# A change to a kernel

A Trainium2 kernel in Tile. Each change is traced through the code before it is run; then its result is given, and at the end why.

## The inputs

From the reference program:

~~~python
kernel_name = 'mk_xattn_ffn_d2_seqx_r2_418c9f'
~~~

The reference program's inputs, by name, type and shape:

~~~text
x: float32 [8, 100, 512]
ctx_1024: float32 [8, 722, 512]
L0_xattn_q_w: float32 [512, 512]
L0_xattn_q_b: float32 [512]
L0_xattn_k_w: float32 [512, 512]
L0_xattn_k_b: float32 [512]
L0_xattn_v_w: float32 [512, 512]
L0_xattn_v_b: float32 [512]
L0_xattn_o_w: float32 [512, 512]
L0_xattn_o_b: float32 [512]
L0_ffn_gamma: float32 [512]
L0_ffn_beta: float32 [512]
L0_ffn_Wg: float32 [8, 512]
L0_ffn_bg: float32 [8]
L0_ffn_W1: float32 [8, 2048, 512]
L0_ffn_b1: float32 [8, 2048]
L0_ffn_W2: float32 [8, 512, 2048]
L0_ffn_b2: float32 [8, 512]
L1_xattn_ln_g: float32 [512]
L1_xattn_ln_b: float32 [512]
L1_xattn_Wq: float32 [512, 1024]
L1_xattn_Wkv: float32 [512, 2048]
L1_xattn_Wm: float32 [512, 1024]
L1_xattn_Wo: float32 [1024, 512]
L1_xattn_bo: float32 [512]
L1_ffn_w_router: float32 [8, 512]
L1_ffn_w_gate: float32 [8, 1024, 512]
L1_ffn_w_up: float32 [8, 1024, 512]
L1_ffn_w_down: float32 [8, 512, 1024]
L1_ffn_ln_gamma: float32 [512]
L1_ffn_ln_beta: float32 [512]
~~~

## The kernel

This version passes the check below. Parts that the changes do not touch are left out, as marked.

~~~python
from contextlib import ExitStack
import concourse.bass as bass
import concourse.tile as tile
from concourse import mybir
from concourse.masks import make_causal_mask, make_identity
from concourse._compat import with_exitstack
F32 = mybir.dt.float32
AF = mybir.ActivationFunctionType
ALU = mybir.AluOpType
AX = mybir.AxisListType
P = 128
D = 512
DC = D // P
B, T, S = 8, 100, 722
NT = B * T
HALF = NT // 2
NTILE = -(-NT // P)
NE = 8
F0, F1 = 2048, 1024
H0, H1 = 32, 64
INNER = 1024
IC = INNER // P
NSC = -(-S // P)
SLAST = S - (NSC - 1) * P
NK = T + S
NKH = NK // 2
EPS = 1e-5
# ... lines 28 to 37 stand in the diff
        self.nc, self.pool, self.pieces, self.tiles = nc, pool, pieces, []
        self.limit = len(pieces)
    def load(self, n, behind=None):
        while len(self.tiles) < min(n, self.limit):
            t = self.pool.tile([P, 4, 512], F32, tag="w", name=f"w{len(self.tiles)}")
            piece = self.pieces[len(self.tiles)]
            if behind is not None:
                self.nc.gpsimd.tensor_copy(t[:1, 0, :1], behind)
            piece = piece() if callable(piece) else piece
            self.nc.sync.dma_start(out=t[:, :, : piece.shape[-1]], in_=piece)
            self.tiles.append(t)
    def get(self, k, ahead=7):
        self.load(k + 1 + ahead)
        return self.tiles[k]
@with_exitstack
def two_layers(ctx: ExitStack, tc: tile.TileContext, a: dict, out: bass.AP):
# ... lines 54 to 56 left out
    rows = [min(P, NT - i * P) for i in range(NTILE)]
    const = ctx.enter_context(tc.tile_pool(name="const", bufs=1))
    wpool = ctx.enter_context(tc.tile_pool(name="weights", bufs=8))
    small = ctx.enter_context(tc.tile_pool(name="small", bufs=2))
# ... lines 61 to 65 left out
    W_L0F = len(pieces)
    owner = [None, None]
# ... lines 68 to 74 left out
    W_L1F = len(pieces)
# ... lines 76 to 78 left out
    weights = Weights(nc, wpool, pieces)
    x = const.tile([P, NTILE, D], F32, name="x")
    nc.vector.memset(x[:, NTILE - 1, :], 0.0)
    for i0, i1 in ((0, 1), (1, 3), (3, NTILE - 1)):
# ... lines 83 to 92 left out
    rank = const.tile([P, NE], F32, name="rank")
    for e in range(NE):
        nc.vector.memset(rank[:, e : e + 1], float(NE - e))
    def param(name, shape, pool=const):
# ... lines 97 to 99 left out
    def moments(src, name):
        st = small.tile([P, 6], F32, tag="st", name=f"st_{name}")
        nc.vector.bn_stats(st, src)
        mv = small.tile([P, 2], F32, tag="mv", name=f"mv_{name}")
        nc.vector.bn_aggr(mv, st)
        return mv
    def factors(mv, tag, twice=False):
        r = small.tile([P, 1], F32, tag=f"r{tag}", name=f"r{tag}")
        if twice:
            nc.scalar.activation(r, mv[:, 1:], AF.Sqrt, bias=eps2, scale=1.0 + EPS)
        else:
            nc.scalar.activation(r, mv[:, 1:], AF.Sqrt, bias=eps)
        nc.vector.reciprocal(r, r)
        t = small.tile([P, 1], F32, tag=f"t{tag}", name=f"t{tag}")
        nc.vector.scalar_tensor_tensor(t, mv[:, :1], -1.0, r, ALU.mult, ALU.mult)
        return r, t
    def scaled(dst, src, r, t):
        nc.vector.tensor_scalar(dst, src, r, t, ALU.mult, ALU.add)
    def broadcast(name, shape, pool):
        t = pool.tile(shape, F32, name=f"p_{name}")
        nc.gpsimd.dma_start(out=t, in_=a[name].partition_broadcast(P))
        return t
    def to_columns(dst, src, t0, w, psum, gamma=None, beta=None, vector=False):
        ps = psum.tile([P, DC, P], F32, tag="tp", name="ps_tp")
        for dc in range(DC):
            nc.tensor.transpose(ps[:, dc, :w], src[:w, dc * P : (dc + 1) * P], ident[:w, :w])
        if gamma is None:
            nc.scalar.copy(dst[:, :, t0 : t0 + w], ps[:, :, :w])
            return
        for dc in range(DC):
            gain, shift = gamma[:, dc : dc + 1], beta[:, dc : dc + 1]
            if vector:
                nc.vector.tensor_scalar(dst[:, dc, t0 : t0 + w], ps[:, dc, :w], gain, shift, ALU.mult, ALU.add)
# ... lines 133 to 254 stand in the diff
        nc.gpsimd.tensor_copy(wide[:1, 0, 0, :1], behind[:1, :1])
        nc.vector.tensor_tensor(
            wide, hot.rearrange("p e s -> p s e").unsqueeze(2).to_broadcast(shape),
            src.unsqueeze(1).to_broadcast(shape), ALU.mult,
        )
# ... lines 260 to 288 stand in the diff
        yT = pool.tile([P, DC, CAP], F32, tag="yT", name="yT")
        for half in range(2):
            py = psum.tile([P, 2, CAP], F32, tag="y", name="ps_y")
            for k in range(2):
                dc = 2 * half + k
                for f in range(nf):
                    nc.tensor.matmul(
                        py[:, k, :n], ws[f // 4][:, f % 4, dc * P : (dc + 1) * P], h[:, f, :n],
                        start=f == 0, stop=f == nf - 1,
                    )
            for k in range(2):
                dc = 2 * half + k
                if bias is None:
                    nc.vector.tensor_copy(yT[:, dc, :n], py[:, k, :n])
# ... lines 303 to 309 stand in the diff
            for dc in range(DC):
# ... lines 311 to 318 stand in the diff
            weights.load(first + 8, raw[:1, 0, :1])
        for k, (e, r0, n, w1, w2) in enumerate(jobs):
            h = hidden(e, n, x, w1, lambda: done and send_back(*done))
            if k + 1 < len(jobs):
                x, raw = arrive(*jobs[k + 1][:3])
            if midway is not None and k == 4:
                midway(raw)
            done = e, r0, n, product(e, n, h, w2)
        send_back(*done)
    def rest(more, work, first, second, bufs):
        v = nc.values_load(more[:1, :1], min_val=0, max_val=1)
        with tc.If(v > 0), tc.tile_pool(name="rest", bufs=bufs) as rp:
# ... lines 331 to 334 left out
            work([
                (e, r0, min(CAP, NT - r0), lambda g, e=e: first(piece, e, g), lambda g, e=e: second(piece, e, g))
                for e in range(NE) for r0 in range(CAPS[e], NT, CAP)
            ])
    def columns_part(dst, xT, w, h, c, psum, evict):
        ps = psum.tile([P, 512], F32, tag="tp", name="ps_col")
        cols = slice(h * HALF, (h + 1) * HALF)
        for dc in range(DC):
            nc.tensor.matmul(
                ps[:, :HALF], w[c // 4][:, dc, (c % 4) * P : (c % 4 + 1) * P], xT[:, dc, cols],
                start=dc == 0, stop=dc == DC - 1,
            )
        evict(dst[:, c, cols], ps[:, :HALF])
    def context_columns(mT, ic, cb, w_m, psum, tag, halves=(0, 1)):
# ... lines 349 to 371 left out
    def project_early(b, cb, w_m, tiles, psum, tags, dma):
        for ic in EARLY[b]:
            mT, mv = tiles()
            for h in range(2):
                context_columns(mT, ic, cb, w_m, psum, tags[0], (h,))
                yield
            dma(out=kept_keys[KEPT[b, ic]], in_=mT)
            context_rows(mv, mT, psum, tags[1], nc.scalar.copy)
            moved(dma, mv, kept_values[KEPT[b, ic]], True)
            yield
    turned_x = ctx.enter_context(tc.tile_pool(name="turned_x", bufs=1))
    def columns_tile(name):
        return turned_x.tile([P, DC, NT], F32, tag="xT", name=name)
    f0 = ctx.enter_context(ExitStack())
    fp = f0.enter_context(tc.tile_pool(name="f0", bufs=1))
    with tc.tile_pool(name="a0", bufs=1) as ap, tc.tile_pool(name="a0w", bufs=3) as aw, tc.tile_pool(
        name="a0s", bufs=1, space=bass.MemoryType.PSUM
    ) as ps_s, tc.tile_pool(name="a0p", bufs=2, space=bass.MemoryType.PSUM) as ps:
        cT = ap.tile([P, DC, B, T], F32, tag="cT", name="cT")
        for dc, queue in enumerate((nc.sync, nc.sync, nc.gpsimd, nc.gpsimd)):
            queue.dma_start(out=cT[:, dc], in_=a["ctxT"][dc * P : (dc + 1) * P, :, :T])
        cTf = cT.rearrange("p c b t -> p c (b t)")
        w_k, w_q, w_v, w_o = (weights.get(k, 0) for k in range(4))
        q_b, k_b = param("q_b", [P, DC], ap), param("k_b", [P, DC], ap)
        v_b, o_b = broadcast("v_b", [P, D], ap), broadcast("o_b", [P, D], ap)
        gamma0, beta0 = param("gamma", [P, DC]), param("beta", [P, DC])
        wg0, bg0 = param("Wg", [P, DC, NE]), param("bg", [1, NE])
        b1 = param("b1", [P, NE, F0 // P])
        gamma1, beta1 = param("ln_g", [P, DC]), param("ln_b", [P, DC])
        wg1 = param("w_router", [P, DC, NE])
        nc.vector.tensor_scalar(q_b, q_b, H0**-0.5, None, ALU.mult)
        mask = ap.tile([T, T], F32, name="mask")
# ... lines 404 to 417 stand in the diff
        v = ap.tile([T, B, D], F32, tag="v", name="v0")
        def columns(c, part):
            dst, src, w, bias, scale = ((qT, xT, w_q, q_b, H0**-0.5), (kT, cTf, w_k, k_b, 1.0))[part // 2]
            columns_part(
                dst, src, [w], part % 2, c, ps,
                lambda o, i: nc.scalar.activation(o, i, AF.Identity, bias=bias[:, c : c + 1], scale=scale),
            )
        def values0(b):
            pv = ps.tile([T, D], F32, tag="tp", name="ps_v0")
            for dc in range(DC):
                nc.tensor.matmul(pv, cT[:, dc, b, :], w_v[:, dc, :], start=dc == 0, stop=dc == DC - 1)
            nc.vector.tensor_tensor(v[:, b, :], pv, v_b[:T], ALU.add)
        def weighed0(c, b):
            sc = ps_s.tile([T, 4, 512], F32, tag="sc", name="ps_sc0")
            cols = slice(b * T, (b + 1) * T)
            for j in range(4):
                r = slice(j * H0, (j + 1) * H0)
                nc.tensor.matmul(sc[:, j, :T], qT[r, c, cols], kT[r, c, cols], start=True, stop=True)
            pr = aw.tile([T, 4, T], F32, tag="pr", name="pr0")
            nc.vector.tensor_tensor(pr, sc[:, :, :T], mask.unsqueeze(1).to_broadcast([T, 4, T]), ALU.add)
            m = small.tile([T, 4], F32, tag="m0", name="m0")
            nc.vector.tensor_reduce(m, pr, AX.X, ALU.max, negate=True)
            s = small.tile([T, 4], F32, tag="s0", name="s0")
            for j in range(4):
                nc.scalar.activation(
                    pr[:, j, :], pr[:, j, :], AF.Exp, bias=m[:, j : j + 1], accum_out=s[:, j : j + 1]
                )
            nc.vector.reciprocal(s, s)
            wide = aw.tile([T, 4, H0], F32, tag="wide", name="wide0")
# ... lines 447 to 449 left out
            pt = ps.tile([T, 4, T], F32, tag="tp", name="ps_pt0")
# ... lines 451 to 455 left out
        def attended0(c, b, prT, wide):
            po = ps.tile([P, 2, T], F32, tag="av", name="ps_av0")
# ... lines 458 to 463 left out
            over = small.tile([P, T], F32, tag="over", name="over0")
# ... lines 465 to 468 left out
        for i in range(NTILE):
            xn = aw.tile([P, D], F32, tag="xn", name="xn0")
# ... lines 471 to 475 left out
        units = [(c, b) for c in range(DC) for b in range(B)]
        prs, prTs = {}, {}
        steps = project_early(
            0, weights.tiles[W_EARLY + 2 : W_L0F], weights.tiles[W_EARLY : W_EARLY + 2], lambda: (
                ap.tile([P, S], F32, tag="nil", name="mT0", bufs=2), aw.tile([P, NSC, P], F32, tag="xn", name="mv0")
            ), ps, ("tp", "av"), nc.sync.dma_start,
        )
        for n in range(len(units) + 2):
            if n >= len(units) - B:
                next(steps)
            if n < len(units):
                c, b = units[n]
# ... lines 488 to 492 left out
            if 0 <= n - 2:
                attended0(*units[n - 2], prTs.pop(n - 2), prs.pop(n - 2)[1])
            if 0 <= n - 1 < len(units):
                prTs[n - 1] = turned0(prs[n - 1][0])
        b2 = param("b2", [NE, D], ap)
        b2T = fp.tile([P, DC, NE], F32, name="b2T")
        pt = ps.tile([P, DC, NE], F32, tag="av", name="ps_b2T")
        for dc in range(DC):
            nc.tensor.transpose(pt[:, dc, :], b2[:, dc * P : (dc + 1) * P], ident[:NE, :NE])
        nc.vector.tensor_copy(b2T, pt)
        pt = ps.tile([1, NE], F32, tag="av", name="ps_bg")
        for dc in range(DC):
            nc.tensor.matmul(pt, beta0[:, dc : dc + 1], wg0[:, dc, :], start=dc == 0, stop=dc == DC - 1)
# ... lines 506 to 517 stand in the diff
                four = ps_s.tile([P, 4, 512], F32, tag="sc", name="ps_o0")
            po = four[:, i % 4, :]
            for c in range(DC):
                nc.tensor.matmul(po[:w], qT[:, c, t0 : t0 + w], w_o[:, c, :], start=c == 0, stop=c == DC - 1)
            nc.vector.tensor_tensor(x[:w, i, :], po[:w], x[:w, i, :], ALU.add)
            mv = moments(x[:, i, :], "f0")
            scaled(xl[:, i, :], x[:, i, :], *factors(mv, "b", twice=True))
            r, t = factors(mv, "a")
            nc.vector.tensor_scalar(r, r, 1.0, None, ALU.add)
# ... lines 527 to 551 stand in the diff
        nc.vector.reciprocal(s, s)
        nc.vector.tensor_tensor(m1, m1, s, ALU.mult)
        nc.vector.tensor_tensor(m2, m2, s, ALU.mult)
    with f0, tc.tile_pool(name="f0w", bufs=2) as fw, tc.tile_pool(
        name="f0p", bufs=2, space=bass.MemoryType.PSUM
    ) as ps:
        cb = fp.tile([P, 2, DC, S // 2], F32, tag="xl", name="cb1")
        def fetch_context(behind):
            for h in range(2):
                nc.gpsimd.tensor_copy(cb[:1, h, 0, :1], behind[:1, 0, :1])
                nc.gpsimd.dma_start(out=cb[:, h], in_=context(1, h))
        NF = F0 // P
        def hidden0(e, n, xg, w1, between):
            h = fw.tile([P, NF, CAP], F32, tag="h", name="h0", bufs=1)
            for g in range(NF // 4):
                w = w1(g)
                for j in range(4):
                    f = 4 * g + j
                    ph = ps.tile([P, CAP], F32, tag="h", name="ps_h0")
                    for dc in range(DC):
                        nc.tensor.matmul(
                            ph[:, :n], w[:, dc, j * P : (j + 1) * P], xg[:, dc, :n],
                            start=dc == 0, stop=dc == DC - 1,
                        )
                    nc.scalar.activation(h[:, f, :n], ph[:, :n], AF.Gelu, bias=b1s[:, e, f : f + 1])
                if g == 0:
                    between()
# ... lines 579 to 587 stand in the diff
            (
                e, 0, CAPS[e], lambda g, k=W_L0F + 8 * e: weights.get(k + g),
                lambda g, k=W_L0F + 8 * e: weights.get(k + 4 + g),
            )
            for e in range(NE)
        ], W_L0F, fetch_context)
        rest(
            more, work0, lambda piece, e, g: piece(of(0, "W1", e, g)), lambda piece, e, g: piece(of(0, "W2", e, g)), 4
        )
        bo = fw.tile([P, D], F32, name="bo", bufs=1)
        nc.scalar.dma_start(out=bo, in_=a["bo"][0].partition_broadcast(P))
        for _ in project_early(
            1, [cb[:, h] for h in range(2)], [weights.get(W_L1A + 2 + g, 0) for g in range(2)], lambda: (
                fw.tile([P, S], F32, tag="xgT", name="mT1"), fw.tile([P, NSC, P], F32, tag="xg", name="mv1")
            ), ps, ("m", "tp"), nc.scalar.dma_start,
        ):
            pass
        xT1 = columns_tile("xT1")
        for i in range(NTILE):
            w = rows[i]
            for k, m in enumerate((m1, m2)):
                y = fw.tile([P, D], F32, tag=f"back{k}", name="back0")
                fetch(y, where, i, k)
                nc.vector.scalar_tensor_tensor(
                    x[:w, i, :], y[:w], m[:w, i : i + 1], x[:w, i, :], ALU.mult, ALU.add
                )
            xn = fw.tile([P, D], F32, tag="y", name="xn1")
# ... lines 615 to 617 left out
        weights.limit = len(pieces)
        weights.load(W_L1A + 8, y[:1, :1])
    with tc.tile_pool(name="a1", bufs=1) as ap, ExitStack() as later, tc.tile_pool(
        name="a1s", bufs=1, space=bass.MemoryType.PSUM
    ) as ps_s, tc.tile_pool(name="a1p", bufs=4, space=bass.MemoryType.PSUM) as ps:
        xT = xT1
        aw = later.enter_context(tc.tile_pool(name="a1w", bufs=2))
        w_q, w_k, w_v, w_m, w_o = (
            [weights.get(W_L1A + 2 * n + g, 0) for g in range(2)] for n in (0, 2, 3, 1, 4)
        )
        qT = ap.tile([P, IC, NT], F32, name="qT1")
        for ic in range(IC):
# ... lines 630 to 632 left out
        def keys(b, ic, cb, whole=True):
            first = (b, ic) not in begun
# ... lines 635 to 641 left out
        def values(b, ic, mT):
            mv = aw.tile([P, NSC, P], F32, tag="mv", name="mv1")
            if (b, ic) in KEPT:
                moved(nc.gpsimd.dma_start, mv, kept_values[KEPT[b, ic]], False)
            else:
                context_rows(mv, mT, ps, "tp", nc.vector.tensor_copy)
            return mv
        def weighed(b, ic, kT, mT):
# ... lines 650 to 659 left out
            for j, sc in enumerate(scs):
                m = small.tile([T, 1], F32, tag=f"m1{j}", name="m1")
                nc.vector.tensor_reduce(m, sc[:, :, :NKH], AX.XY, ALU.max, negate=True)
                pr = aw.tile([T, NK], F32, tag=f"pr{j}", name="pr1")
# ... lines 664 to 669 left out
            share, over = shares[b * IC + ic], aw.tile([P, T], F32, tag="share", name="over1", bufs=4)
# ... lines 671 to 678 left out
                pt = ps.tile([P, NSC - 1, T], F32, tag="tp", name="ps_ptA")
# ... lines 680 to 682 left out
                pt = ps.tile([P, 2, T], F32, tag="tp", name="ps_ptB")
# ... lines 684 to 689 left out
        def attended(b, ic, v, mv, prT, over):
            po = ps.tile([P, T], F32, tag="tp", name="ps_av1")
# ... lines 692 to 697 left out
            mine = qT[:, ic, b * T : (b + 1) * T]
            nc.scalar.copy(mine, po)
            return lambda: nc.vector.tensor_tensor(mine, mine, over, ALU.mult)
        shared = {}
        def batch(b):
# ... lines 703 to 705 left out
            if any((b, ic) not in KEPT for ic in range(IC)):
                cb = aw.tile([P, 2, DC, S // 2], F32, tag="cb", name="cb")
# ... lines 708 to 711 left out
            if ("kT", half) not in shared:
                kT = shared["kT", half] = ap.tile([P, IC, HALF], F32, tag="kT", name="kT1")
                for ic in range(IC):
                    columns_part(
                        kT, xT[:, :, half * HALF : (half + 1) * HALF], w_k, 0, ic, ps, lambda o, i: nc.scalar.copy(o, i)
                    )
            v = aw.tile([T, INNER], F32, tag="v", name="v1")
            for g in range(2):
                pv = ps.tile([T, 512], F32, tag="tp", name="ps_v1")
                for dc in range(DC):
                    nc.tensor.matmul(
                        pv, xT[:, dc, b * T : (b + 1) * T], w_v[g][:, dc, :], start=dc == 0, stop=dc == DC - 1
                    )
                nc.vector.tensor_copy(v[:, g * 512 : (g + 1) * 512], pv)
            shared[b] = cb, shared["kT", half], v
# ... lines 727 to 732 stand in the diff
            mT = keys(b, ic, cb)
            if (b, ic) in KEPT and n + 1 < len(units) and units[n + 1] not in KEPT:
                b_, ic_ = units[n + 1]
                keys(b_, ic_, batch(b_)[0], whole=False)
            if before is not None:
                turn = turned(*before[4])
            mv = values(b, ic, mT)
            here = b, ic, v, mv, weighed(b, ic, kT, mT)
            if divide is not None:
                divide()
# ... lines 743 to 758 stand in the diff
        gain = fp.tile([P, D], F32, name="gain")
# ... lines 760 to 778 stand in the diff
        nc.vector.reciprocal(m1, m1)
        nc.vector.tensor_tensor(m2, m2, m1, ALU.mult)
        NF = F1 // P
        def hidden1(e, n, xg, wgu, between):
            h = fw.tile([P, NF, CAP], F32, tag="h", name="h1")
            for g in range(NF // 4):
                wg, wu = wgu(g)
                for j in range(4):
                    pg = ps.tile([P, CAP], F32, tag="h", name="ps_g")
                    pu = ps.tile([P, CAP], F32, tag="rt", name="ps_u")
                    for p_, w_ in ((pg, wg), (pu, wu)):
                        for dc in range(DC):
                            nc.tensor.matmul(
                                p_[:, :n], w_[:, dc, j * P : (j + 1) * P], xg[:, dc, :n],
                                start=dc == 0, stop=dc == DC - 1,
                            )
                    sg = fw.tile([P, CAP], F32, tag="sg", name="sg")
                    nc.scalar.activation(sg[:, :n], pg[:, :n], AF.Silu)
                    nc.vector.tensor_tensor(h[:, 4 * g + j, :n], pu[:, :n], sg[:, :n], ALU.mult)
                if g == 0:
                    between()
# ... lines 800 to 808 stand in the diff
                e, 0, CAPS[e], lambda g, k=W_L1F + 6 * e: (weights.get(k + 2 * g), weights.get(k + 2 * g + 1, 6)),
                lambda g, k=W_L1F + 6 * e: weights.get(k + 4 + g),
            )
            for e in range(NE)
        ], W_L1F)
        rest(
            more, work1, lambda piece, e, g: (piece(of(1, "w_gate", e, g)), piece(of(1, "w_up", e, g))),
            lambda piece, e, g: piece(of(1, "w_down", e, g)), 2,
        )
        acc = fp.tile([P, NTILE, D], F32, name="acc")
        nc.vector.memset(acc[:, NTILE - 1, :], 0.0)
        for i in range(NTILE):
            w = rows[i]
            for k, m in enumerate((m1, m2)):
                y = fw.tile([P, D], F32, tag=f"back{k}", name="back1")
                fetch(y, where, i, k)
                if k == 0:
                    nc.vector.tensor_scalar(acc[:w, i, :], y[:w], m[:w, i : i + 1], None, ALU.mult)
                else:
                    nc.vector.scalar_tensor_tensor(
                        acc[:w, i, :], y[:w], m[:w, i : i + 1], acc[:w, i, :], ALU.mult, ALU.add
                    )
        for i in range(NTILE):
            w = rows[i]
            nc.gpsimd.tensor_tensor(x[:, i, :], x[:, i, :], bias, ALU.add)
            scaled(acc[:, i, :], acc[:, i, :], *factors(moments(acc[:, i, :], "out"), "a"))
            nc.vector.tensor_tensor(acc[:, i, :], acc[:, i, :], gain, ALU.mult)
            nc.vector.tensor_tensor(x[:, i, :], x[:, i, :], acc[:, i, :], ALU.add)
            nc.sync.dma_start(out=y_out[i * P : i * P + w], in_=x[:w, i, :])
def kernel(**inputs):
# ... lines 839 to 852 left out
    a0, f0, a1, f1 = "L0_xattn_", "L0_ffn_", "L1_xattn_", "L1_ffn_"
# ... lines 854 to 897 left out
~~~

## The check

Each version is built for the chip and then run in the instruction-level simulator with its race detector on. The run must end, and the outputs must be finite and agree with the reference within bounds. A version can fail by a data race, a semaphore race, a deadlock, NaN or inf, wrong values, a read of memory that it has not written, or a refusal by the build. The simulator fills memory that was never written with NaN and refuses most reads of bytes that still belong to an earlier tile. Tile gives a tile its slot at its first write; tiles of one tag take their slots in the order in which the code first writes them, while other ready work may be reordered; a deadlock over slots is found when the kernel is built. The race detector takes semaphore waits and drains, with what follows from them, as order. Queue order serves between TensorE's matmuls and transposes, except in the row-tile case below; on another engine it does not order a compute instruction's write after an earlier compute instruction's read, whatever the distance. It also counts as data races, when nothing orders them, two engines on one PSUM bank and 32-partition quadrant, reads included; two matmuls from different row tiles of one tiling mode into one bank and quadrant; and two Pool instructions in which different Q7 cores both read or both write the same 16 partitions, the cores being counted from each operand's start partition. A wait on an engine's compute instruction covers its earlier compute instructions. Most reads of SBUF or PSUM bytes last written under another tensor's name are refused, padding included.

## Change 1, to the kernel above

~~~diff
--- before.py
+++ after.py
@@ -28,10 +28,9 @@
 EARLY = ((0, 1, 2, 3, 4, 5, 6, 7), (0, 1, 3, 5, 6, 7))
 KEPT = {u: k for k, u in enumerate((b, ic) for b in range(len(EARLY)) for ic in EARLY[b])}
 CAPS = (256, 240, 228, 220, 204, 200, 184, 176)
-STARTS = tuple(sum(CAPS[:s]) for s in range(NE))
 CAP = CAPS[0]
-OVER = NT - CAPS[-1]
-ROWS = sum(CAPS) + NE * OVER
+ROWS = NE * NT
+GROUPS = ((0, 3), (3, 5), (5, NTILE)), ((0, 2), (2, 4), (4, 5), (5, NTILE))
 LAST = NT - NT // P * P
 class Weights:
     def __init__(self, nc, pool, pieces):
@@ -133,122 +132,136 @@
             else:
                 nc.scalar.activation(dst[:, dc, t0 : t0 + w], ps[:, dc, :w], AF.Identity, bias=shift, scale=gain)
     def router_logits(lg, i, xT, wg, bg, psum, tag):
-        w, t0 = rows[i], i * P
+        w = rows[i]
         ps = psum.tile([P, NE], F32, tag=tag, name="ps_lg")
         for dc in range(DC):
             nc.tensor.matmul(
-                ps[:w], xT[:, dc, t0 : t0 + w], wg[:, dc, :], start=dc == 0, stop=dc == DC - 1 and bg is None
+                ps[:w], xT[:, dc, :w], wg[:, dc, :], start=dc == 0, stop=dc == DC - 1 and bg is None
             )
         if bg is not None:
             nc.tensor.matmul(ps[:w], ones[:, :w], bg, start=False, stop=True)
         nc.vector.tensor_copy(lg[:w, i, :], ps[:w])
     def over_experts(t):
-        return t.unsqueeze(2).to_broadcast([P, NTILE, NE])
-    def largest(v, pool, name):
-        m = pool.tile([P, NTILE], F32, tag=f"m_{name}", name=f"m_{name}")
-        nc.vector.tensor_reduce(m, v, AX.X, ALU.max)
-        at = pool.tile([P, NTILE, NE], F32, tag=f"at_{name}", name=f"at_{name}")
-        nc.vector.tensor_tensor(at, v, over_experts(m), ALU.is_equal)
-        nc.vector.tensor_tensor(at, at, rank.unsqueeze(1).to_broadcast([P, NTILE, NE]), ALU.mult)
-        first = pool.tile([P, NTILE], F32, tag="first", name=f"first_{name}")
-        nc.vector.tensor_reduce(first, at, AX.X, ALU.max)
-        nc.vector.tensor_tensor(at, at, over_experts(first), ALU.is_equal)
-        return m, at
-    def two_largest(v, below, pool, name):
-        m1, at1 = largest(v, pool, f"{name}1")
-        rest = pool.tile([P, NTILE, NE], F32, tag="rest", name=f"rest_{name}")
-        nc.vector.scalar_tensor_tensor(rest, at1, below, v, ALU.mult, ALU.add)
-        m2, at2 = largest(rest, pool, f"{name}2")
-        return m1, at1, m2, at2
+        return t.unsqueeze(2).to_broadcast([*t.shape, NE])
     upper = const.tile([P, P], F32, name="upper")
     nc.gpsimd.memset(upper, 1.0)
     nc.gpsimd.affine_select(upper, upper, [[1, P]], ALU.is_gt, 0.0, base=0, channel_multiplier=-1)
     every = const.tile([P, P], F32, name="every")
     nc.vector.memset(every, 1.0)
-    places_of = const.tile([P, 3, NE], F32, name="places_of")
-    count = const.tile([P, NE], F32, name="count")
+    count, base, caps = (const.tile([P, NE], F32, name=n) for n in ("count", "base", "caps"))
     for s in range(NE):
         nc.vector.memset(count[:, s : s + 1], float(s))
-        for k, n in enumerate((STARTS[s], CAPS[s], sum(CAPS) + s * OVER - STARTS[s] - CAPS[s])):
-            nc.vector.memset(places_of[:, k, s : s + 1], float(n))
-    def row_of(s, r):
-        return STARTS[s] + r if r < CAPS[s] else sum(CAPS) + s * OVER + r - CAPS[s]
+        nc.vector.memset(base[:, s : s + 1], float(s * NT))
+        nc.vector.memset(caps[:, s : s + 1], float(CAPS[s]))
     dram = ctx.enter_context(tc.tile_pool(name="dram", bufs=1, space=bass.MemoryType.DRAM))
     sent = dram.tile([ROWS, D], F32, name="sent")
     answers = dram.tile([ROWS, D], F32, name="answers")
     kept_keys = dram.tile([len(KEPT), P, S], F32, name="kept_keys")
     shares = dram.tile([B * IC, 2, T], F32, name="shares")
     kept_values = dram.tile([len(KEPT), P, NSC, P], F32, name="kept_values")
-    def places(at1, at2, pool, psum, tag, name):
-        sel = pool.tile([P, NTILE + 1, NE], F32, tag="sel", name=f"sel_{name}")
-        nc.vector.memset(sel[:, NTILE - 1 :, :], 0.0)
-        nc.vector.tensor_tensor(sel[:, : NTILE - 1, :], at1[:, : NTILE - 1, :], at2[:, : NTILE - 1, :], ALU.add)
-        nc.vector.tensor_tensor(
-            sel[:LAST, NTILE - 1, :], at1[:LAST, NTILE - 1, :], at2[:LAST, NTILE - 1, :], ALU.add
-        )
-        before = pool.tile([P, NTILE + 1, NE], F32, tag="before", name=f"before_{name}")
-        nc.vector.memset(before[:, 0, :], 0.0)
-        for i in range(NTILE):
-            nc.vector.tensor_tensor(before[:, i + 1, :], before[:, i, :], sel[:, i, :], ALU.add)
-        ps = psum.tile([P, NTILE + 1, NE], F32, tag=tag, name=f"ps_rank_{name}")
-        nc.tensor.matmul(ps, every, before, start=True, stop=False)
-        nc.tensor.matmul(ps, upper, sel, start=False, stop=True)
-        tot = ps[:, NTILE, :]
-        square = [P, NE, NE]
-        key = pool.tile([P, NE], F32, tag="key", name=f"key_{name}")
-        nc.vector.scalar_tensor_tensor(key, tot, float(NE), rank, ALU.mult, ALU.add)
-        hot = pool.tile(square, F32, tag="hot", name=f"hot_{name}")
-        nc.vector.tensor_tensor(
-            hot, key.unsqueeze(1).to_broadcast(square), key.unsqueeze(2).to_broadcast(square), ALU.is_gt
-        )
-        slot = pool.tile([P, NE], F32, tag="slot", name=f"slot_{name}")
-        nc.vector.tensor_reduce(slot, hot, AX.X, ALU.add)
-        nc.vector.tensor_tensor(
-            hot, slot.unsqueeze(2).to_broadcast(square), count.unsqueeze(1).to_broadcast(square), ALU.is_equal
-        )
-        three = [P, 3, NE, NE]
-        wide = pool.tile(three, F32, tag="wide", name=f"wide_{name}")
-        nc.vector.tensor_tensor(
-            wide, hot.unsqueeze(1).to_broadcast(three), places_of.unsqueeze(2).to_broadcast(three), ALU.mult
-        )
-        mine = pool.tile([P, 3, NE], F32, tag="mine", name=f"mine_{name}")
-        nc.vector.tensor_reduce(mine, wide, AX.X, ALU.add)
-        all_ = [P, NTILE, NE]
-        over = pool.tile(all_, F32, tag="over", name=f"over_{name}")
-        nc.vector.tensor_tensor(over, ps[:, :NTILE, :], mine[:, 1:2, :].to_broadcast(all_), ALU.is_ge)
-        nc.vector.tensor_tensor(over, over, mine[:, 2:3, :].to_broadcast(all_), ALU.mult)
-        where = pool.tile(all_, F32, tag="where", name=f"where_{name}")
-        nc.vector.tensor_tensor(where, ps[:, :NTILE, :], mine[:, 0:1, :].to_broadcast(all_), ALU.add)
-        nc.vector.tensor_tensor(where, where, over, ALU.add)
-        out = []
-        for k, at in enumerate((at1, at2)):
-            pick = pool.tile([P, NTILE, NE], F32, tag="pick", name=f"pick{k}_{name}")
-            nc.vector.tensor_tensor(pick, at, where, ALU.mult)
-            place = pool.tile([P, NTILE], F32, tag="place", name=f"place{k}_{name}")
-            nc.vector.tensor_reduce(place, pick, AX.X, ALU.add)
-            whole = pool.tile([P, NTILE], mybir.dt.int32, tag=f"whole{k}", name=f"whole{k}_{name}")
-            nc.vector.tensor_copy(whole, place)
-            out.append(whole)
-        who = pool.tile(square, F32, tag="who", name=f"who_{name}")
-        nc.vector.tensor_tensor(
-            who, hot.rearrange("p e s -> p s e"), count.unsqueeze(1).to_broadcast(square), ALU.mult
-        )
-        first = pool.tile([P, NE], F32, tag="firsts", name=f"firsts_{name}")
-        nc.vector.tensor_reduce(first, who, AX.X, ALU.add)
-        experts = pool.tile([P, NE], mybir.dt.int32, tag="experts", name=f"experts_{name}")
-        nc.vector.tensor_copy(experts, first)
-        much = pool.tile([P, NE], F32, tag="much", name=f"much_{name}")
-        nc.vector.tensor_tensor(much, tot, mine[:, 1, :], ALU.is_gt)
-        most = pool.tile([P, 1], F32, tag="most", name=f"most_{name}")
-        nc.vector.tensor_reduce(most, much, AX.X, ALU.max)
-        more = pool.tile([P, 1], mybir.dt.int32, tag="more", name=f"more_{name}")
-        nc.vector.tensor_copy(more, most)
-        return out, more, experts, hot
-    def owners(layer, experts):
-        owner[layer] = [
-            nc.values_load(experts[:1, s : s + 1], engines=[mybir.EngineType.SP], min_val=0, max_val=NE - 1)
-            for s in range(NE)
-        ]
+    routes = ctx.enter_context(tc.tile_pool(name="routes", bufs=1))
+    square = [P, NE, NE]
+    class Route:
+        def __init__(self, layer, psum, tag):
+            self.layer, self.psum, self.tag = layer, psum, tag
+            self.logits = routes.tile([P, NTILE, NE], F32, tag="logits", name=f"logits{layer}")
+            nc.vector.memset(self.logits, 0.0)
+            self.m = [routes.tile([P, NTILE], F32, tag=f"m{k}", name=f"m{k}_{layer}") for k in range(2)]
+            self.where = [
+                routes.tile([P, NTILE], mybir.dt.int32, tag=f"where{k}", name=f"where{k}_{layer}") for k in range(2)
+            ]
+            self.sel = routes.tile([P, NTILE, NE], F32, tag="sel", name=f"sel{layer}")
+            nc.vector.memset(self.sel[:, NTILE - 1, :], 0.0)
+            self.before = routes.tile([P, NTILE + 1, NE], F32, tag="before", name=f"before{layer}")
+            nc.vector.memset(self.before[:, 0, :], 0.0)
+        def temp(self, shape, name, type=F32):
+            return routes.tile(shape, type, tag=name, name=f"{name}_{self.layer}")
+        def largest(self, v, m, name):
+            g = v.shape[1]
+            nc.vector.tensor_reduce(m, v, AX.X, ALU.max)
+            at = self.temp([P, NTILE, NE], f"at{name}")[:, :g, :]
+            nc.vector.tensor_tensor(at, v, over_experts(m), ALU.is_equal)
+            nc.vector.tensor_tensor(at, at, rank.unsqueeze(1).to_broadcast([P, g, NE]), ALU.mult)
+            first = self.temp([P, NTILE], "first")[:, :g]
+            nc.vector.tensor_reduce(first, at, AX.X, ALU.max)
+            nc.vector.tensor_tensor(at, at, over_experts(first), ALU.is_equal)
+            return at
+        def group(self, i0, i1, xn):
+            g, v = i1 - i0, self.logits[:, i0:i1, :]
+            at1 = self.largest(v, self.m[0][:, i0:i1], 1)
+            other = self.temp([P, NTILE, NE], "other")[:, :g, :]
+            nc.vector.scalar_tensor_tensor(other, at1, -3e38, v, ALU.mult, ALU.add)
+            at2 = self.largest(other, self.m[1][:, i0:i1], 2)
+            full = g if i1 < NTILE else g - 1
+            if full:
+                nc.vector.tensor_tensor(self.sel[:, i0 : i0 + full, :], at1[:, :full], at2[:, :full], ALU.add)
+            if full < g:
+                nc.vector.tensor_tensor(self.sel[:LAST, i1 - 1, :], at1[:LAST, full], at2[:LAST, full], ALU.add)
+            for i in range(i0, i1):
+                nc.vector.tensor_tensor(self.before[:, i + 1, :], self.before[:, i, :], self.sel[:, i, :], ALU.add)
+            ps = self.psum.tile([P, NTILE + 1, NE], F32, tag=self.tag, name=f"ps_rank{self.layer}")
+            more = int(i1 == NTILE)
+            nc.tensor.matmul(ps[:, : g + more, :], every, self.before[:, i0 : i1 + more, :], start=True, stop=False)
+            nc.tensor.matmul(ps[:, :g, :], upper, self.sel[:, i0:i1, :], start=False, stop=True)
+            row = self.temp([P, NTILE, NE], "row")[:, :g, :]
+            nc.vector.tensor_tensor(row, ps[:, :g, :], base.unsqueeze(1).to_broadcast([P, g, NE]), ALU.add)
+            for k, at in enumerate((at1, at2)):
+                pick = self.temp([P, NTILE, NE], "pick")[:, :g, :]
+                nc.vector.tensor_tensor(pick, at, row, ALU.mult)
+                place = self.temp([P, NTILE], "place")[:, :g]
+                nc.vector.tensor_reduce(place, pick, AX.X, ALU.add)
+                nc.vector.tensor_copy(self.where[k][:, i0:i1], place)
+            if more:
+                self.total = self.temp([P, NE], "total")
+                nc.vector.tensor_copy(self.total, ps[:, g, :])
+            for i in range(i0, i1):
+                for k in range(2):
+                    d = nc.gpsimd.indirect_dma_start(
+                        out=sent, out_offset=bass.IndirectOffsetOnAxis(ap=self.where[k][: rows[i], i : i + 1], axis=0),
+                        in_=xn(i)[: rows[i], :], in_offset=None,
+                    )
+                    tc.declare_no_dep(d.ins, group=f"send{self.layer}", reason="rows differ")
+                    tc.add_to_no_dep_group(f"send{self.layer}", d.ins)
+        def order(self, load):
+            key = self.temp([P, NE], "key")
+            nc.vector.scalar_tensor_tensor(key, self.total, float(NE), rank, ALU.mult, ALU.add)
+            hot = self.hot = self.temp(square, "hot")
+            nc.vector.tensor_tensor(
+                hot, key.unsqueeze(1).to_broadcast(square), key.unsqueeze(2).to_broadcast(square), ALU.is_gt
+            )
+            slot = self.temp([P, NE], "slot")
+            nc.vector.tensor_reduce(slot, hot, AX.X, ALU.add)
+            nc.vector.tensor_tensor(
+                hot, slot.unsqueeze(2).to_broadcast(square), count.unsqueeze(1).to_broadcast(square), ALU.is_equal
+            )
+            who = self.temp(square, "who")
+            nc.vector.tensor_tensor(
+                who, hot.rearrange("p e s -> p s e"), count.unsqueeze(1).to_broadcast(square), ALU.mult
+            )
+            first = self.temp([P, NE], "firsts")
+            nc.vector.tensor_reduce(first, who, AX.X, ALU.add)
+            experts = self.temp([P, NE], "experts", mybir.dt.int32)
+            nc.vector.tensor_copy(experts, first)
+            owner[self.layer] = []
+            for s in range(NE):
+                owner[self.layer].append(nc.values_load(
+                    experts[:1, s : s + 1], engines=[mybir.EngineType.SP, mybir.EngineType.Pool],
+                    min_val=0, max_val=NE - 1,
+                ))
+                if s == 0:
+                    load()
+            who = self.temp(square, "who2")
+            nc.vector.tensor_tensor(who, hot, caps.unsqueeze(1).to_broadcast(square), ALU.mult)
+            mine = self.temp([P, NE], "mine")
+            nc.vector.tensor_reduce(mine, who, AX.X, ALU.add)
+            nc.vector.tensor_tensor(mine, self.total, mine, ALU.is_gt)
+            most = self.temp([P, 1], "most")
+            nc.vector.tensor_reduce(most, mine, AX.X, ALU.max)
+            self.more = self.temp([P, 1], "more", mybir.dt.int32)
+            nc.vector.tensor_copy(self.more, most)
+    def rows_of(table, layer, s, r, n):
+        of_all = table.rearrange("(e r) d -> e r d", e=NE)
+        return of_all[bass.ds(owner[layer][s], 1), r : r + n, :].rearrange("o r d -> (o r) d")
     def by_order(hot, src, n, pool, name, behind):
         shape = [P, NE, n, NE]
         wide = pool.tile(shape, F32, tag=f"o_{name}", name=f"o_{name}")
@@ -260,29 +273,18 @@
         dst = pool.tile([P, NE, n], F32, name=f"s_{name}")
         nc.vector.tensor_reduce(dst, wide, AX.X, ALU.add)
         return dst
-    def send(xn, where, name):
-        for i in range(NTILE):
-            w = rows[i]
-            for k in range(2):
-                d = nc.gpsimd.indirect_dma_start(
-                    out=sent, out_offset=bass.IndirectOffsetOnAxis(ap=where[k][:w, i : i + 1], axis=0),
-                    in_=xn[:w, i, :], in_offset=None,
-                )
-                tc.declare_no_dep(d.ins, group=f"send_{name}", reason="places differ")
-                tc.add_to_no_dep_group(f"send_{name}", d.ins)
     def fetch(dst, where, i, k):
         w = rows[i]
         nc.gpsimd.indirect_dma_start(
             out=dst[:w, :], out_offset=None,
             in_=answers, in_offset=bass.IndirectOffsetOnAxis(ap=where[k][:w, i : i + 1], axis=0),
         )
-    def arrived(e, r0, n, pool, psum, gamma=None, beta=None):
+    def arrived(layer, e, r0, n, pool, psum, gamma=None, beta=None):
         xg = pool.tile([P, CAP // P, D], F32, tag="xg", name="xg")
         xT = pool.tile([P, DC, CAP], F32, tag="xgT", name="xgT")
         for s in range(-(-n // P)):
             w = min(P, n - s * P)
-            row = row_of(e, r0) + s * P
-            nc.gpsimd.dma_start(out=xg[:w, s, :], in_=sent[row : row + w, :])
+            nc.gpsimd.dma_start(out=xg[:w, s, :], in_=rows_of(sent, layer, e, r0 + s * P, w))
             to_columns(xT, xg[:, s, :], s * P, w, psum, gamma, beta, vector=True)
         return xT, xg
     def products(n, h, ws, nf, pool, psum, bias=None):
@@ -303,7 +305,7 @@
                 else:
                     nc.vector.tensor_scalar(yT[:, dc, :n], py[:, k, :n], bias[:, dc : dc + 1], None, ALU.add)
         return yT
-    def returned(e, r0, n, yT, pool, psum):
+    def returned(layer, e, r0, n, yT, pool, psum):
         for s in range(-(-n // P)):
             w = min(P, n - s * P)
             pt = psum.tile([P, DC, P], F32, tag="tp", name="ps_yt")
@@ -311,8 +313,7 @@
                 nc.tensor.transpose(pt[:w, dc, :], yT[:, dc, s * P : s * P + w], ident)
             y = pool.tile([P, D], F32, tag="y", name="y")
             nc.vector.tensor_copy(y[:w], pt[:w].rearrange("p c d -> p (c d)"))
-            row = row_of(e, r0) + s * P
-            nc.gpsimd.dma_start(out=answers[row : row + w, :], in_=y[:w])
+            nc.gpsimd.dma_start(out=rows_of(answers, layer, e, r0 + s * P, w), in_=y[:w])
     def work_off(jobs, arrive, hidden, product, send_back, first=None, midway=None):
         (x, raw), done = arrive(*jobs[0][:3]), None
         if first is not None:
@@ -404,14 +405,14 @@
         make_causal_mask(nc, mask, -1e30)
         nil = ap.tile([P, 1024], F32, tag="nil", name="nil", bufs=2)
         nc.gpsimd.memset(nil, 0.0)
-        for t in (sent, answers):
-            for r0, r1 in ((0, sum(CAPS)), (sum(CAPS), ROWS)):
-                flat = t[r0:r1].rearrange("r d -> (r d)").rearrange("(p f) -> p f", p=P)
-                n = (r1 - r0) * D // P
-                for k in range(0, n, 1024):
-                    if t is sent or r0:
-                        nc.sync.dma_start(out=flat[:, k : min(n, k + 1024)], in_=nil[:, : min(1024, n - k)])
+        def fill(table):
+            flat = table.rearrange("r d -> (r d)").rearrange("(p f) -> p f", p=P)
+            n = ROWS * D // P
+            for k in range(0, n, 1024):
+                nc.sync.dma_start(out=flat[:, k : min(n, k + 1024)], in_=nil[:, : min(1024, n - k)])
+        fill(sent)
         weights.load(W_L0F)
+        fill(answers)
         xT = columns_tile("xT0")
         qT = ap.tile([P, DC, NT], F32, name="qT0")
         kT = ap.tile([P, DC, NT], F32, tag="kT", name="kT0")
@@ -506,12 +507,14 @@
         nc.vector.tensor_tensor(bg0, pt, bg0, ALU.add)
         nc.vector.tensor_tensor(wg0, wg0, gamma0.unsqueeze(2).to_broadcast([P, DC, NE]), ALU.mult)
         xl = fp.tile([P, NTILE, D], F32, tag="xl", name="xl0")
-        xT = columns_tile("xTf0")
-        pr = fp.tile([P, NTILE, NE], F32, name="lg0")
-        nc.vector.memset(pr, 0.0)
+        route, xTf = Route(0, ps, "av"), columns_tile("xTf0")
         def logits0(i):
-            to_columns(xT, xl[:, i, :], i * P, rows[i], ps)
-            router_logits(pr, i, xT, wg0, bg0, ps, "av")
+            xT = xTf[:, :, i * P : i * P + rows[i]]
+            to_columns(xT, xl[:, i, :], 0, rows[i], ps)
+            router_logits(route.logits, i, xT, wg0, bg0, ps, "av")
+            for i0, i1 in GROUPS[0]:
+                if i1 == i + 1:
+                    route.group(i0, i1, lambda i: xl[:, i, :])
         for i in range(NTILE):
             w, t0 = rows[i], i * P
             if i % 4 == 0:
@@ -527,25 +530,24 @@
             nc.scalar.activation(x[:, i, :], x[:, i, :], AF.Identity, bias=t, scale=r)
             if i > 0:
                 logits0(i - 1)
+                next(steps)
         logits0(NTILE - 1)
-        m = small.tile([P, NTILE], F32, tag="mr", name="m_f0")
-        nc.vector.tensor_reduce(m, pr, AX.X, ALU.max)
-        nc.vector.tensor_tensor(pr, pr, over_experts(m), ALU.subtract)
+        route.order(lambda: weights.load(W_L0F + 2))
+        for _ in steps:
+            pass
+        where, more, (m1, m2) = route.where, route.more, route.m
+        b1s = by_order(route.hot, b1.rearrange("p e f -> p f e"), F0 // P, fp, "b1", where[1])
+        b2s = by_order(route.hot, b2T, DC, fp, "b2", where[1])
+        pr = fp.tile([P, NTILE, NE], F32, name="pr0")
+        nc.vector.tensor_tensor(pr, route.logits, over_experts(m1), ALU.subtract)
         nc.scalar.activation(pr, pr, AF.Exp)
         total = small.tile([P, NTILE], F32, tag="sr", name="s_f0")
-        m1, at1, m2, at2 = two_largest(pr, -4.0, fp, "f0")
-        where, more, experts, hot = places(at1, at2, fp, ps, "av", "f0")
-        owners(0, experts)
-        weights.load(W_L0F + 2)
-        for _ in steps:
-            pass
-        b1s = by_order(hot, b1.rearrange("p e f -> p f e"), F0 // P, fp, "b1", where[1])
-        b2s = by_order(hot, b2T, DC, fp, "b2", where[1])
-        send(xl, where, "f0")
         nc.vector.tensor_reduce(total, pr, AX.X, ALU.add)
         nc.vector.reciprocal(total, total)
-        nc.vector.tensor_tensor(m1, m1, total, ALU.mult)
+        nc.vector.tensor_tensor(m2, m2, m1, ALU.subtract)
+        nc.scalar.activation(m2, m2, AF.Exp)
         nc.vector.tensor_tensor(m2, m2, total, ALU.mult)
+        nc.vector.tensor_copy(m1, total)
         s = small.tile([P, NTILE], F32, tag="sr", name="s2_f0")
         nc.vector.scalar_tensor_tensor(s, m1, 1.0, m2, ALU.mult, ALU.add)
         nc.vector.tensor_scalar(s, s, 1e-8, None, ALU.add)
@@ -579,9 +581,9 @@
             return h
         def work0(jobs, first=None, midway=None):
             work_off(
-                jobs, lambda e, r0, n: arrived(e, r0, n, fw, ps, gamma0, beta0), hidden0,
+                jobs, lambda e, r0, n: arrived(0, e, r0, n, fw, ps, gamma0, beta0), hidden0,
                 lambda e, n, h, w2: products(n, h, [w2(g) for g in range(NF // 4)], NF, fw, ps, b2s[:, e, :]),
-                lambda e, r0, n, yT: returned(e, r0, n, yT, fw, ps), first, midway,
+                lambda e, r0, n, yT: returned(0, e, r0, n, yT, fw, ps), first, midway,
             )
         weights.limit = W_L1A + 4
         work0([
@@ -727,6 +729,30 @@
             return shared[b]
         units = [(b + 2 * k, ic) for b in range(2) for ic in range(IC) for k in range(2)]
         units += [(b, ic) for b in range(4, B) for ic in range(IC)]
+        route = Route(1, ps, "tp")
+        sends = {}
+        def output(i):
+            w, t0 = rows[i], i * P
+            po = ps.tile([P, D], F32, tag="tp", name="ps_o1")
+            for c in range(IC):
+                nc.tensor.matmul(
+                    po[:w], qT[:, c, t0 : t0 + w], w_o[c // 4][:, c % 4, :], start=c == 0, stop=c == IC - 1
+                )
+            nc.vector.tensor_tensor(x[:w, i, :], po[:w], x[:w, i, :], ALU.add)
+            xn = sends[i] = aw.tile([P, D], F32, tag="xn", name="xnf1")
+            scaled(xn, x[:, i, :], *factors(moments(x[:, i, :], "f1"), "a"))
+            xTf = aw.tile([P, DC, P], F32, tag="pr0", name="xTf1")
+            to_columns(xTf, xn, 0, w, ps)
+            router_logits(route.logits, i, xTf, wg1, None, ps, "tp")
+            for i0, i1 in GROUPS[1]:
+                if i1 == i + 1:
+                    route.group(i0, i1, lambda i: sends[i])
+        last = [max(n for n, (b, ic) in enumerate(units) if b * T < i * P + rows[i] and (b + 1) * T > i * P) for i in range(NTILE)]
+        due, n = {}, 0
+        for i in range(NTILE):
+            n = max(n + 2, last[i] + 3)
+            if n < len(units):
+                due[n] = i
         before = divide = None
         for n, (b, ic) in enumerate(units):
             cb, kT, v = batch(b)
@@ -743,16 +769,14 @@
             if before is not None:
                 divide = attended(*before[:4], *turn)
             before = here
+            if n in due:
+                output(due[n])
         divide()
         attended(*before[:4], *turned(*before[4]))()
         for i in range(NTILE):
-            w, t0 = rows[i], i * P
-            po = ps.tile([P, D], F32, tag="tp", name="ps_o1")
-            for c in range(IC):
-                nc.tensor.matmul(
-                    po[:w], qT[:, c, t0 : t0 + w], w_o[c // 4][:, c % 4, :], start=c == 0, stop=c == IC - 1
-                )
-            nc.vector.tensor_tensor(x[:w, i, :], po[:w], x[:w, i, :], ALU.add)
+            if i not in due.values():
+                output(i)
+        route.order(lambda: weights.load(W_L1F + 2))
     with tc.tile_pool(name="f1", bufs=1) as fp, tc.tile_pool(name="f1w", bufs=2) as fw, tc.tile_pool(
         name="f1p", bufs=2, space=bass.MemoryType.PSUM
     ) as ps:
@@ -760,19 +784,7 @@
         nc.scalar.dma_start(out=gain, in_=a["ln_gamma"].partition_broadcast(P))
         bias = fp.tile([P, D], F32, name="bias")
         nc.scalar.dma_start(out=bias, in_=a["ln_beta"].partition_broadcast(P))
-        xT = columns_tile("xTf1")
-        xn = fp.tile([P, NTILE, D], F32, name="xnf1")
-        lg = fp.tile([P, NTILE, NE], F32, name="lg1")
-        nc.vector.memset(lg, 0.0)
-        for i in range(NTILE):
-            scaled(xn[:, i, :], x[:, i, :], *factors(moments(x[:, i, :], "f1"), "a"))
-            to_columns(xT, xn[:, i, :], i * P, rows[i], ps)
-            router_logits(lg, i, xT, wg1, None, ps, "rt")
-        m1, at1, m2, at2 = two_largest(lg, -3e38, fp, "f1")
-        where, more, experts, _ = places(at1, at2, fp, ps, "rt", "f1")
-        owners(1, experts)
-        weights.load(W_L1F + 2)
-        send(xn, where, "f1")
+        where, more, (m1, m2) = route.where, route.more, route.m
         nc.vector.tensor_tensor(m2, m2, m1, ALU.subtract)
         nc.scalar.activation(m2, m2, AF.Exp)
         nc.vector.tensor_scalar(m1, m2, 1.0, None, ALU.add)
@@ -800,9 +812,9 @@
             return h
         def work1(jobs, first=None):
             work_off(
-                jobs, lambda e, r0, n: arrived(e, r0, n, fw, ps), hidden1,
+                jobs, lambda e, r0, n: arrived(1, e, r0, n, fw, ps), hidden1,
                 lambda e, n, h, wd: products(n, h, [wd(g) for g in range(NF // 4)], NF, fw, ps),
-                lambda e, r0, n, yT: returned(e, r0, n, yT, fw, ps), first,
+                lambda e, r0, n, yT: returned(1, e, r0, n, yT, fw, ps), first,
             )
         work1([
             (
~~~

### Trace

1. Diff in order.
- Constants: STARTS and OVER go; ROWS = 8*800 = 6400; GROUPS is added.
- router_logits reads `xT[:, dc, :w]`; over_experts takes any width.
- places, send and owners become class Route, in a new bufs=1 pool "routes" with base and caps in const. Sends go per group.
- rows_of addresses `sent` and `answers` by owner register, which is now loaded on SP and Pool.
- arrived, returned and both fills use the new layout.
- Layer 0: logits0 calls group, `next(steps)` joins the output loop, and gate arithmetic uses raw logits.
- Layer 1: output(i) moves into the attention loop, with aw tag "xn" (new) and tag "pr0" for xTf; order runs at the end of a1; f1 loses its router.

2. Fill. `n = ROWS * D // P` = 25600, and steps of 1024 give 25 whole pieces, the last 24576:25600. Both tables are written everywhere. An expert's region starts at e*800 and its rank is below 800, so the largest row is 6399. In `rest`, `min(CAP, NT - r0)` keeps r0+n at or below 800. A capacity read of rows not sent finds zeros in layer 0 and finite old rows in layer 1, whose answers are not fetched.

3. Group, layer 0, first trip (0,3): g=3, full=3, more=0. `self.sel[:, 0:3]` is written on 128 partitions; `before[1..3]` follow from before[0], which was memset. The first matmul covers ps[:, :3] with start=True and the second the same columns. Middle trip (3,5): before[3:5] exists already. Last (5,7): full=1, sel[:,5] is written whole, sel[:32,6] is written over the memset of `self.sel[:, NTILE - 1, :]`. more=1, so the first matmul covers columns 0..2 and the second 0..1.

4. Is `ps[:, g, :]` valid when the stop matmul does not cover it? The first matmul overwrote it after clearing the bank's bits. The Trainium skill (PSUM) says that on hardware last_mm has no observable effect and a synchronised read in mid-group is allowed; here the read comes after the stop matmul. The total is every^T @ before[7], the full count. Only one tensor_tensor input, ps, is in PSUM.

5. Temporaries with bufs=1: at1 and at2 are read by the two pick products before the next group writes its own. "first" ends in largest(1) before largest(2) writes it; "pick" and "place" end at the copy to where[k]. No tile is held across a later request of its own tag: logits, m, sel, before and where are one each per layer, and layer 0's last use (fetch, then the m1/m2 combine in f0) is written before `Route(1, ps, "tp")`. No slot cycle.

6. Selection. is_equal on `at` after rank: first is at least 1, so zeros do not match. `-3e38 * at1 + v` stays finite. Rows 32 to 127 of tile 6 have zero logits from the memset; their places are not sent, since `: rows[i]` cuts them.

7. Layer 0 gates. total = sum exp(l - m1); m2 = exp(m2-m1)/total; m1 = 1/total. Before, m1 was exp(0)=1 over total. The same numbers. pr reads m1 before `tensor_copy(m1, total)`.

8. order. hot[e,s] says slot of e is s; who2 = hot*caps over s, reduced to the cap of e; `is_gt` against total gives overflow. The load at s == 0 calls weights.load(W_L0F + 2): two pieces, both of slot 0 by `k=W_L0F + 8 * e`, and owner[layer] holds one entry by then. In layer 1, slot 0 has pieces 0 to 5. Enough.

9. Generator. project_early yields 3 times for 8 ic, 24 in all. The unit loop calls next for n=24..33, ten times, and the output loop for i=1..6, six. Sixteen is under 24; the rest is drained by `for _ in steps`. PSUM tags "tp" and "av" have two slots each, and between yields only SBUF mT and mv are kept. The "nil" tag has two slots; nil frees once fill(answers) is done, which waits on no step.

10. rows_of on Pool: registers are loaded with engines SP and Pool, and both users, `nc.gpsimd.dma_start` in arrived and returned, are on Pool. `(o r) d` joins a dim of size 1 with n rows; whether rearrange accepts it when n differs from 800 is not shown. Lines 331 to 334 and `of` are left out.

11. Order on `sent`. The no-dep group covers sends only, whose rows differ by expert and rank. Fill, arrived reads and the layer change still carry Tile's dependencies. In layer 1, nothing but the grouped sends touches `sent` in the attention loop, so grouped writers stand together.

12. Layer 1 schedule. units: n 0..15 alternate batches 0 and 2, 16..31 batches 1 and 3, then 8 each for 4..7; 64 in all. Tile 0 (rows 0..127, batches 0,1): last is unit 30, so due at 33. Tile 1: 35. Tile 2: 37. Tile 3 (batches 3,4,5): last 47, due 50. Tile 4: 58. Tiles 5 and 6: 66 and 68, after the loop.

13. Is qT final at output(0)? Unit 30 is attended in iteration 31, and its deferred multiply `divide()` runs in iteration 32. Output(0) is written after iteration 33's work. Later units write columns of other batches. Tile 3 at 50: unit 47 is divided at 49. After the loop both `divide()` and the final `attended(...)()` precede the remaining outputs. x is altered by output, but attention reads xT1, made before.

14. aw "pr0", two slots. At output after iteration n, pr(n) waits to be turned in n+1, and pr(n-1) was turned already. xTf takes that slot; pr(n+1) is written after turned(pr(n)), so a slot frees. xTf is 4*128*4 = 2048 bytes, pr 822*4 = 3288. router_logits reads only `:w`, which to_columns wrote under xTf's name.

15. aw "xn", two slots: groups (0,2), (2,4), (4,5), (5,7) hold at most two tiles, and each group issues its sends before the next xn is written. No cycle. Whether another "xn" stands in left-out lines of a1w cannot be read.

16. PSUM in a1: po, ps_tp, ps_lg and ps_rank all use "tp" with four banks, each evacuated before the next step needs it; no new tag. In a0 "av" is existing.

17. w_o is now read at n=33. Its pieces are W_L1A+8 and +9, needing slots of w_q (pieces 0, 1), which end with qT's first computation. The load does not wait on anything after output.

18. Space. a1 gains xn, 2*2048 = 4096 bytes, and routes about 3.3 KiB; f1 loses xnf1 at 14 KiB. The a1 total hangs on left-out tiles (mT, prT), so it cannot be formed; the visible tiles are large, which leaves this as an open risk of refusal.

19. Weighing. No printed line orders two accesses wrongly, reads unwritten bytes or changes a value. The riskiest new access is output's read of qT inside the loop, closed by `n = max(n + 2, last[i] + 3)`. Remaining risk: space in a1 and the dynamic rearrange, both build refusals. The forecast is a pass.

Verdict before the run: it passes the check (chance of passing: 72 in 100).

### Result

The version passed the check.

## Why change 1 passed

A near version was refused by the build:

~~~text
ValueError: Not enough space for pool "a0w" with 23.875 kb per partition, max_allocated=0 in MemoryType.SB. There was 21.78125 kb per partition left
  Pool allocated at kernel.py:388
  line 904, in kernel: two_layers(tc, aps, out)
~~~

From that version to this one:

~~~diff
--- before.py
+++ after.py
@@ -31,5 +31,5 @@
 CAP = CAPS[0]
 ROWS = NE * NT
-GROUPS = ((0, 3), (3, 5), (5, NTILE))
+GROUPS = ((0, 3), (3, 5), (5, NTILE)), ((0, 2), (2, 4), (4, 5), (5, NTILE))
 LAST = NT - NT // P * P
 class Weights:
@@ -406,9 +406,12 @@
         nil = ap.tile([P, 1024], F32, tag="nil", name="nil", bufs=2)
         nc.gpsimd.memset(nil, 0.0)
-        flat = sent.rearrange("r d -> (r d)").rearrange("(p f) -> p f", p=P)
-        n = ROWS * D // P
-        for k in range(0, n, 1024):
-            nc.sync.dma_start(out=flat[:, k : min(n, k + 1024)], in_=nil[:, : min(1024, n - k)])
+        def fill(table):
+            flat = table.rearrange("r d -> (r d)").rearrange("(p f) -> p f", p=P)
+            n = ROWS * D // P
+            for k in range(0, n, 1024):
+                nc.sync.dma_start(out=flat[:, k : min(n, k + 1024)], in_=nil[:, : min(1024, n - k)])
+        fill(sent)
         weights.load(W_L0F)
+        fill(answers)
         xT = columns_tile("xT0")
         qT = ap.tile([P, DC, NT], F32, name="qT0")
@@ -505,10 +508,10 @@
         nc.vector.tensor_tensor(wg0, wg0, gamma0.unsqueeze(2).to_broadcast([P, DC, NE]), ALU.mult)
         xl = fp.tile([P, NTILE, D], F32, tag="xl", name="xl0")
-        route = Route(0, ps, "av")
+        route, xTf = Route(0, ps, "av"), columns_tile("xTf0")
         def logits0(i):
-            xT = aw.tile([P, DC, P], F32, tag="xT", name="xTf0", bufs=2)
+            xT = xTf[:, :, i * P : i * P + rows[i]]
             to_columns(xT, xl[:, i, :], 0, rows[i], ps)
             router_logits(route.logits, i, xT, wg0, bg0, ps, "av")
-            for i0, i1 in GROUPS:
+            for i0, i1 in GROUPS[0]:
                 if i1 == i + 1:
                     route.group(i0, i1, lambda i: xl[:, i, :])
@@ -737,10 +740,10 @@
                 )
             nc.vector.tensor_tensor(x[:w, i, :], po[:w], x[:w, i, :], ALU.add)
-            xn = sends[i] = aw.tile([P, D], F32, tag="xn", name="xnf1", bufs=3)
+            xn = sends[i] = aw.tile([P, D], F32, tag="xn", name="xnf1")
             scaled(xn, x[:, i, :], *factors(moments(x[:, i, :], "f1"), "a"))
-            xTf = aw.tile([P, DC, P], F32, tag="xTf", name="xTf1", bufs=1)
+            xTf = aw.tile([P, DC, P], F32, tag="pr0", name="xTf1")
             to_columns(xTf, xn, 0, w, ps)
             router_logits(route.logits, i, xTf, wg1, None, ps, "tp")
-            for i0, i1 in GROUPS:
+            for i0, i1 in GROUPS[1]:
                 if i1 == i + 1:
                     route.group(i0, i1, lambda i: sends[i])
~~~

The tight place that the message names is SBUF during layer 0's attention. There `logits0` runs inside the pools `a0`, `a0w` and `f0`, while the new pool `routes` is already open.

The near version took each turned tile by `aw.tile([P, DC, P], F32, tag="xT", name="xTf0", bufs=2)`. That is 4·128·4 = 2048 bytes in each of two slots, 4 KiB more in `a0w`. The message gives the rule: the pool asked for 23.875 KiB and 21.78125 KiB were left. Without the tag, `a0w` needs 19.875 KiB, which is below that figure.

The passing version writes `route, xTf = Route(0, ps, "av"), columns_tile("xTf0")` and slices it with `xT = xTf[:, :, i * P : i * P + rows[i]]`. `columns_tile` uses tag "xT" in `turned_x` with bufs=1, and `xT0` already sized that slot, so no space is added. The earlier kernel took `columns_tile("xTf0")` there too. Sharing the slot costs only a wait: `xT0` is read for qT, and xTf0 is first written in the output loop, after the attention units.

The view is only `rows[i]` columns wide. `to_columns(xT, xl[:, i, :], 0, rows[i], ps)` fills it from 0, and `router_logits` reads `:w`, so no unwritten column is read.

On a chip. No chip run of this version is shown, and a pass in the simulator leaves that open.

The trace in hindsight. The forecast was right, but its space check left out a place. Step 18 weighed only `a1` and `f1`; the near version overflowed in layer 0's `a0w`, and no step asks why `columns_tile("xTf0")` adds nothing there.

Step 18 is also false in "routes about 3.3 KiB": the printed tiles total 2960 bytes, about 2.9 KiB before padding. Step 3's "before[3:5] exists already" holds for before[3] only: the first trip ends at before[3], and before[4] is written in the middle trip itself, ahead of the matmul that reads it, so nothing goes wrong.

Steps 12 and 13 decided the early outputs: the due values 33, 35, 37, 50 and 58 recount, with 66 and 68 left for after the loop, and unit 30 is divided at iteration 32.

The pass shows that none of the doubts left open caused a refusal: step 10's `(o r) d` rearrange, step 15's possible other users of "xn", and step 18's a1 total.

To carry over. When per-tile work moves into an earlier phase, add each new tag's bytes times its bufs to the pools open in that phase, and see whether an existing slot of the same size can hold the tile once its last reader is done.
